# A change to a kernel

A Trainium2 kernel in raw Bass. Each change is traced through the code before it is run; then its result is given, and at the end why.

## The inputs

From the reference program:

~~~python
kernel_name = 'mk_decoder_preln_d1_seqx_r4_f136d1'
~~~

The reference program's inputs, by name, type and shape:

~~~text
x: float32 [4, 512, 256]
ctx_1024: float32 [4, 512, 256]
L0_attn_W_in: float32 [768, 256]
L0_attn_conv_w: float32 [384, 1, 4]
L0_attn_conv_b: float32 [384]
L0_attn_W_g: float32 [768, 384]
L0_attn_b_g: float32 [768]
L0_attn_forget_base: float32 [384]
L0_attn_W_out: float32 [256, 384]
L0_xattn_wq: float32 [256, 256]
L0_xattn_bq: float32 [256]
L0_xattn_wk: float32 [256, 256]
L0_xattn_bk: float32 [256]
L0_xattn_wv: float32 [256, 256]
L0_xattn_bv: float32 [256]
L0_xattn_wo: float32 [256, 256]
L0_xattn_bo: float32 [256]
L0_xattn_pos_bias: float32 [512, 512]
L0_xattn_gamma: float32 [256]
L0_xattn_beta: float32 [256]
L0_xattn_w1: float32 [256, 1024]
L0_xattn_b1: float32 [1024]
L0_xattn_w2: float32 [1024, 256]
L0_xattn_b2: float32 [256]
L0_ffn_wqkv: float32 [2, 256, 1536]
L0_ffn_q_scale: float32 [2, 64]
L0_ffn_k_scale: float32 [2, 64]
L0_ffn_wo: float32 [2, 512, 256]
L0_ffn_ln_g: float32 [2, 256]
L0_ffn_ln_b: float32 [2, 256]
L0_ffn_w1: float32 [2, 256, 1364]
L0_ffn_b1: float32 [2, 1364]
L0_ffn_w2: float32 [2, 682, 256]
L0_ffn_b2: float32 [2, 256]
~~~

## The kernel

This version passes the check below. Parts that the changes do not touch are left out, as marked.

~~~python
from contextlib import ExitStack
import concourse.bass as bass
from concourse import mybir
F32 = mybir.dt.float32
F32R = mybir.dt.float32r
ALU = mybir.AluOpType
ACT = mybir.ActivationFunctionType
AX_X = mybir.AxisListType.X
P = 128
NB, T, D = 4, 512, 256
TT = T // P
NT = NB * TT
KD = D // P
# ... lines 14 to 18 left out
LAYERS, HEADS, DH = 2, 8, 64
INNER = HEADS * DH
KI = INNER // P
# ... lines 22 to 25 left out
WM_PIECE = 356
WM_QUARTER = WM_PIECES * WM_PIECE
WIN_COLS, WG_COLS = KD * 2 * RH, KR * 2 * RH
W1_COLS, W2_COLS = KD * 2 * HID, KH * D
WM_COLS = NB * WM_QUARTER
HFULL = (KH - 1) * P
G_LAST = 64
L_LAST = 64
# ... lines 34 to 39 stand in the diff
BETA_EPS = 1e-6
FAR = 1e30
C_CONVW, C_CONVB, C_BG, C_FB = 0, 12, 15, 21
C_BQ, C_BK, C_BV, C_B1 = 24, 26, 28, 30
NCOL = 38
# ... lines 45 to 48 left out
def build(nc, x, ctx_in, cols_in, rows_in, w_in, w_gate, w_out, wq, wk, wv, wo_x, pos_bias,
          w1_x, w2_x, lcols_in, qk_scale, rope, wqkv, wo_l, wm_l, out):
    with ExitStack() as ctx:
        def sb(name, shape, dt=F32, stack=ctx):
            return stack.enter_context(nc.sbuf_tensor(name, shape, dt))
        def signals(names):
            return [ctx.enter_context(nc.semaphore(n)) for n in names.split()]
        bank = [ctx.enter_context(nc.psum_tensor(f"bank{i}", [P, 512], F32)) for i in range(8)]
        stream = sb("stream", [P, NT, D])
        cols = sb("cols", [P, NCOL])
        ident = sb("ident", [P, P])
        minus_half = sb("minus_half", [P, 2 * HEADS])
        mask = sb("mask", [P, 2 * P])
# ... lines 62 to 69 left out
        inner = sb("inner", [P, NT, D])
        w_stage = sb("w_stage", [P, KD * 3 * INNER])
# ... lines 72 to 74 left out
        wo_sb = sb("wo_sb", [P, KI, D])
# ... lines 76 to 87 left out
        emb = sb("emb", [P, NT, D], stack=st12)
# ... lines 89 to 135 left out
        wqkv_hi = sb("wqkv_hi", [P, KD, 3 * INNER], F32R)
        wqkv_lo = sb("wqkv_lo", [P, KD, 3 * INNER], F32R)
# ... lines 138 to 141 left out
        q_t = sb("q_t", [P, KI, P])
        squares = sb("squares", [P, 2, INNER])
        rot = sb("rot", [P, 4, INNER])
        wm_hi = sb("wm_hi", [P, WM_COLS], F32R)
        wm_lo = sb("wm_lo", [P, WM_COLS], F32R)
        q_tok = sb("q_tok", [P, 2, INNER])
        k_tok = sb("k_tok", [P, 2, INNER])
# ... lines 149 to 152 left out
        v_tok = sb("v_tok", [P, TT, INNER])
# ... lines 154 to 157 left out
        shifted = sb("shifted", [P, TT, P])
        h_t = sb("h_t", [P, KD, T])
        shifts = (shifted, squares[:, 0, :].rearrange("p (t c) -> p t c", c=P))
        st_att = ExitStack()
        rsum_heads = sb("rsum_heads", [P, HEADS, DH], stack=st_att)
# ... lines 163 to 171 stand in the diff
        hidden_lo = sb("hidden_lo", [P, KH - 1, T], F32R)
        (x0_in, xr_in, col_in, w1s_in, wg_in, aft_in, ctx_sem, pos_in, mlp_in) = signals(
            "x0_in xr_in col_in w1s_in wg_in aft_in ctx_sem pos_in mlp_in")
        (pool_ready, fb_step, fb_vec, ready_consts) = signals("pool_ready fb_step fb_vec ready_consts")
# ... lines 176 to 187 left out
        (c_zero, c_tab, c_xs, c_xt, c_xt_out, c_p, c_sq, c_v, c_ss, c_clip, c_rn, c_rq, c_rope, c_add,
         c_kn, c_t, c_kt, c_qt, c_qk, c_tt, c_ex, c_pt, c_pt_out, c_pv, c_ri, c_rb, c_rt, c_rt_out, c_ot_out,
         c_wo, c_res) = signals(
            "c_zero c_tab c_xs c_xt c_xt_out c_p c_sq c_v c_ss c_clip c_rn c_rq c_rope c_add c_kn c_t "
            "c_kt c_qt c_qk c_tt c_ex c_pt c_pt_out c_pv c_ri c_rb c_rt c_rt_out c_ot_out c_wo c_res")
# ... lines 193 to 207 left out
        tiles = lambda b: bass.ts(b, TT) if not isinstance(b, int) else slice(b * TT, (b + 1) * TT)
# ... lines 209 to 212 left out
        def wait_alone(engine, sem, value):
            engine.wait_ge(sem, value)
            if not isinstance(value, int):
                engine.nop(nofuse=True)
        @block.sync
        def _(sp):
# ... lines 219 to 224 left out
            sp.dma_start(stream[:, 2 * TT:NT, :], xv[:, 2 * TT:NT, :]).then_inc(xr_in, 16)
# ... lines 226 to 232 left out
            for i, src in enumerate((wq, wk, wv)):
                sp.dma_start(w_raw[:, i * KD * D:(i + 1) * KD * D], src.rearrange("p k n -> p (k n)"))\
# ... lines 235 to 237 left out
            sp.wait_ge(a_in, 6 * NB)
            sp.dma_start(emb[:, 0:NT - TT, :], cv[:, 0:NT - TT, :]).then_inc(ctx_sem, 16)
            sp.wait_ge(a_full, 6 * NB)
            sp.dma_start(emb[:, NT - TT:NT, :], cv[:, NT - TT:NT, :]).then_inc(ctx_last, 16)
# ... lines 242 to 247 stand in the diff
                sp.dma_start(wo_sb[:, :, :], wo_l[l]).then_inc(wo_in, 16)
            def load_mlp(l, b):
                sp.dma_start(w_stage[:, 0:WM_QUARTER], wm_l[l, :, b * WM_QUARTER:(b + 1) * WM_QUARTER])\
                    .then_inc(wm_in, 16)
            def stack_weights(l):
# ... lines 253 to 255 left out
                for row, src in ((0, hi[0:HLAST + 1, :]), (HLAST + 1, lo[0:FIT, :]), (L_LAST, hi[0:HLAST, :]),
                                 (L_LAST + HLAST, lo[FIT:HLAST, :]), (P - 1, lo[HLAST:HLAST + 1, :])):
                    sp.dma_start(dst[row:row + src.shape[0], :], src).then_inc(w2_stacked, 16)
            def stack_last(m):
                src = last_in[:, :].bitcast(F32)
                sp.wait_ge(d_hi, KH * m + 1)
                sp.dma_start(src[HLAST + 1:L_LAST, :], src[0:FIT, :]).then_inc(d_stacked, 16)
                sp.dma_start(src[L_LAST + HLAST:P - 1, :], src[FIT:HLAST, :]).then_inc(d_stacked, 16)
            def shift(l, b):
                m = l * NB + b
                dst = shifts[b % 2]
                sp.wait_ge(c_res, l * NT + b * TT + TT)
                if b == 1:
                    sp.wait_ge(c_ss, NT * (l + 1))
# ... lines 270 to 298 left out
        def _(pool):
            pool.memset(ident[:, :], 0.0).then_inc(pool_ready, 1)
            pool.memset(minus_half[:, :], -0.5).then_inc(pool_ready, 1)
            pool.memset(raw[:, :, 0:TAPS - 1], 0.0).then_inc(pool_ready, 1)
            pool.memset(mask[:, :], 0.0).then_inc(pool_ready, 1)
            pool.memset(quarter[:, :], 0.25 * (1.0 + BETA_EPS)).then_inc(pool_ready, 1)
            pool.wait_ge(pool_ready, 5)
            pool.affine_select(out=ident[:, :], in_=ident[:, :], compare_op=ALU.not_equal, fill=1.0, base=0,
                               pattern=[[-1, P]], channel_multiplier=1).then_inc(ready_consts, 1)
            pool.affine_select(out=mask[:, :], in_=mask[:, :], compare_op=ALU.is_ge, fill=FAR, base=P,
                               pattern=[[-1, 2 * P]], channel_multiplier=1).then_inc(pool_ready, 1)
            pool.wait_ge(pool_ready, 6)
            pool.affine_select(out=mask[:, :], in_=mask[:, :], compare_op=ALU.is_ge, fill=FAR, base=0,
                               pattern=[[1, 2 * P]], channel_multiplier=-1).then_inc(ready_consts, 1)
            def rstd_of(n):
                wait_alone(pool, n_aggr, 4 * n + 4)
                pool.tensor_scalar(var_eps[:, :], mean_var[:, :, 1], 1.0, LN_EPS, ALU.mult, ALU.add)\
# ... lines 316 to 318 left out
            def round_conv(b):
                for j in range(KR):
# ... lines 321 to 323 left out
                    pool.tensor_scalar(conv_hi[:, j, :], convs[b % 2][:, j, :], 1.0, 0.0, ALU.mult, ALU.add)\
# ... lines 325 to 334 left out
            for k in range(KR):
                raw_k = w_raw[:, WIN_COLS + k * 2 * RH:WIN_COLS + (k + 1) * 2 * RH]
                pool.tensor_scalar(w_gate_hi[:, k, :], raw_k, 1.0, 0.0, ALU.mult, ALU.add).then_inc(wg_hi, 1)
# ... lines 338 to 363 left out
            def add_b2(b):
# ... lines 365 to 367 left out
                pool.tensor_tensor(a_b2[:, :, :], a_tok[:, :, :],
                                   rows[:, R_B2:R_B2 + 1, :].to_broadcast([P, TT, D]), ALU.add).then_inc(b_ab2, 1)
# ... lines 370 to 379 left out
            for i, (hi, lo) in enumerate(pieces):
                pool.tensor_scalar(hi, raw_piece(i, hi), 1.0, 0.0, ALU.mult, ALU.add).then_inc(wx_hi, 1)
# ... lines 382 to 409 left out
            def copy_tile(n, tile, par, batch_done):
                pool.wait_ge(b_res, batch_done)
                if not (isinstance(n, int) and n < 2):
                    wait_alone(pool, c_xt, n - 1)
                pool.tensor_copy(x_tile[:, par, :], inner[:, tile, :]).then_inc(c_xs, 1)
            def rotate(n, par):
                for i, dst in enumerate((q_tok, k_tok)):
                    pool.wait_ge(c_rope, 6 * n + 3 * i + 3)
                    if not (isinstance(n, int) and n < 2):
                        pool.wait_ge(c_t, 2 * n - 2)
                    pool.tensor_tensor(dst[:, par, :], rot[:, 2 * i, :], rot[:, 2 * i + 1, :], ALU.add)\
                        .then_inc(c_add, 1)
            def spread_sums(n):
                pool.wait_ge(c_rt, n)
                wait_alone(pool, c_ri, n + 1)
                pool.tensor_copy(rsum_heads[:, :, :], row_rsum[:, :].unsqueeze(2).to_broadcast([P, HEADS, DH]))\
                    .then_inc(c_rb, 1)
            def rnorm(n, par):
                pool.wait_ge(c_ss, n + 1)
                if not (isinstance(n, int) and n == 0):
# ... lines 430 to 439 left out
            def split_mlp_weights(l, b, piece):
                m = l * NB + b
                src = w_stage[:, piece * WM_PIECE:(piece + 1) * WM_PIECE]
                dst = bass.ds(b * WM_QUARTER + piece * WM_PIECE, WM_PIECE)
                wait_alone(pool, wm_in, 16 * m + 16)
                pool.tensor_copy(wm_hi[:, dst], src).then_inc(wm_copied, 1)
                pool.wait_ge(wm_copied, WM_PIECES * m + piece + 1)
                pool.tensor_tensor(wm_lo[:, dst], src, wm_hi[:, dst].bitcast(F32), ALU.subtract)\
                    .then_inc(wm_split, 1)
            def zero_first(l):
                pool.wait_ge(c_ss, NT * (l + 1))
                pool.memset(shifts[1][0:1, 0, :], 0.0).then_inc(d_zero, 1)
            def last_columns(l):
                pool.wait_ge(wm_split, WM_PIECES * NB * (l + 1))
                for dst, src in ((w1_last_hi, wm_hi), (w1_last_lo, wm_lo)):
                    cols_of = src[:, 0:W1_COLS].bitcast(F32).rearrange("p (k n) -> p k n", k=KD)
                    pool.tensor_copy(dst[:, :, 0:HLAST], cols_of[:, :, HFULL:HID]).then_inc(w1_last, 1)
                    pool.tensor_copy(dst[:, :, G_LAST:G_LAST + HLAST], cols_of[:, :, HID + HFULL:2 * HID])\
                        .then_inc(w1_last, 1)
# ... lines 459 to 469 stand in the diff
                    split_mlp_weights(l, b, w - 1)
            def mlp_rstd(m):
                wait_alone(pool, d_aggr, 4 * m + 4)
                pool.tensor_scalar(var_eps[:, :], mean_var[:, :, 1], 1.0, LN_EPS, ALU.mult, ALU.add)\
# ... lines 474 to 498 left out
            for l in range(LAYERS):
                n0 = l * NT
# ... lines 501 to 511 left out
                if l < LAYERS - 1:
                    for w in range(3):
                        copy_tile(n0 + NT + w, w, w % 2, (l + 1) * NB + 1)
                    for w in range(2):
                        rotate(n0 + NT + w, w)
                        rnorm(n0 + NT + w, w)
            for b in range(NB):
                pool.wait_ge(b_res, NB * LAYERS + b + 1)
                pool.tensor_tensor(stream[:, tiles(b), :], stream[:, tiles(b), :], inner[:, tiles(b), :], ALU.add)\
                    .then_inc(out_sum, 1)
        @block.vector
        def _(dve):
# ... lines 524 to 529 left out
            def norm_apply(n, b, to_inner):
                dve.wait_ge(n_rstd, n + 1)
                for t in range(TT):
# ... lines 533 to 537 left out
                    elif t == TT - 1:
# ... lines 539 to 546 left out
            def conv_taps(b, j):
                dve.wait_ge(a_tap0, 3 * b + j + 1)
                for k in range(1, TAPS):
                    ins = dve.scalar_tensor_tensor(
                        convs[b % 2][:, j, :], raw[:, j, TAPS - 1 - k:TAPS - 1 - k + T],
                        cols[:, C_CONVW + TAPS * j + TAPS - 1 - k:C_CONVW + TAPS * j + TAPS - k],
                        convs[b % 2][:, j, :], ALU.mult, ALU.add)
# ... lines 554 to 567 left out
            def recurrence(b):
# ... lines 569 to 574 left out
                for j in range(KR):
                    dve.wait_ge(a_xs, 3 * b + j + 1)
                    dve.tensor_tensor_scan(scanned[:, j, :], alpha[:, j, :], th_in[:, j, :], 0.0, ALU.mult,
                                           ALU.add).then_inc(a_scan, 1)
# ... lines 579 to 591 left out
            def embed(b, n):
# ... lines 593 to 600 left out
                dve.tensor_tensor(normed[:, :, :], normed[:, :, :], emb[:, tiles(b), :], ALU.add).then_inc(b_emb, 1)
            def keys_values(b):
# ... lines 603 to 610 left out
                for m in range(KD):
                    dve.wait_ge(b_kmax, 4 * b + 2 + m + 1)
                    dve.tensor_scalar(kstat[:, m, 2:3], kstat[:, m, 1:2], cols[:, C_BK + m:C_BK + m + 1], None,
                                      ALU.add).then_inc(b_kbias, 1)
                for m in range(KD):
                    dve.wait_ge(b_full, 6 * b + 2 + m + 1)
                    dve.wait_ge(b_ek, 2 * b + m + 1)
                    dve.scalar_tensor_tensor(ekv[:, m, :], bank[4 + m][:, :], cols[:, C_BV + m:C_BV + m + 1],
                                             ek[:, m, :], ALU.add, ALU.mult).then_inc(b_ekv, 1)
# ... lines 620 to 630 left out
            def lstat(i, s, src, done, of):
                for t in range(TT):
                    dve.wait_ge(done, of + t // 2 + 1)
                    dve.bn_stats(lstats[:, s, t, :], src[:, t, :]).then_inc(l_stats, 1)
# ... lines 635 to 637 left out
            def norm_affine(i, s, src, dst, order, done):
# ... lines 639 to 643 left out
                for t in range(TT):
                    dve.wait_ge(l_mid, 4 * order + t + 1)
                    dve.scalar_tensor_tensor(dst[:, t, :], src[:, t, :], lrstd[:, s, t:t + 1], rows[:, R_BETA, :],
                                             ALU.mult, ALU.add).then_inc(done, 1)
# ... lines 648 to 688 left out
            dve.tensor_tensor(fb_tmp[:, 2, :], fb_tmp[:, 2, :], fb_tmp[:, 0, :], ALU.add).then_inc(fb_vec, 1)
# ... lines 690 to 773 left out
            def tables(l):
                for i in range(4):
                    s = qk_scale_sb[:, l, i // 2, :].unsqueeze(1)
                    sign = (-QK_SCALE, 1.0)[i // 2]
                    src = rope_sb[:, i, :, :]
                    dst = rope_l[:, i, :, :]
                    if i % 2:
                        for lo, other in ((0, DH // 2), (DH // 2, 0)):
                            dve.scalar_tensor_tensor(dst[:, :, lo:lo + DH // 2], src[:, :, lo:lo + DH // 2], sign,
                                                     s[:, :, other:other + DH // 2].to_broadcast([P, TT, DH // 2]),
                                                     ALU.mult, ALU.mult).then_inc(c_tab, 1)
                    else:
                        dve.scalar_tensor_tensor(dst, src, sign, s.to_broadcast([P, TT, DH]), ALU.mult, ALU.mult)\
                            .then_inc(c_tab, 1)
            def rope_products(n, w, i):
                src = bank[i][:, :].rearrange("p (h d) -> p h d", d=DH)
                dve.wait_ge(c_sq, 2 * n + i + 1)
                if not (isinstance(n, int) and n == 0):
                    dve.wait_ge(c_add, 2 * n - 1 + i)
                cos = rope_l[:, 2 * i, w:w + 1, :].to_broadcast([P, HEADS, DH])
                dve.tensor_tensor(rot[:, 2 * i, :].rearrange("p (h d) -> p h d", d=DH), src, cos, ALU.mult)\
                    .then_inc(c_rope, 1)
                rotated = rot[:, 2 * i + 1, :].rearrange("p (h d) -> p h d", d=DH)
                for lo, other in ((0, DH // 2), (DH // 2, 0)):
                    sin = rope_l[:, 2 * i + 1, w:w + 1, lo:lo + DH // 2].to_broadcast([P, HEADS, DH // 2])
                    dve.tensor_tensor(rotated[:, :, lo:lo + DH // 2], src[:, :, other:other + DH // 2], sin,
                                      ALU.mult).then_inc(c_rope, 1)
            def sum_squares(n):
                dve.wait_ge(c_sq, 2 * n + 2)
                dve.wait_ge(c_clip, n)
                dve.tensor_reduce(norms[:, 0, :], squares[:, :, :].rearrange("p i (h d) -> p (i h) d", d=DH), AX_X,
                                  ALU.add).then_inc(c_ss, 1)
            def norm_keys(n, par):
                dve.wait_ge(c_add, 2 * n + 2)
                dve.wait_ge(c_rn, n + 1)
                k = k_tok[:, par, :].rearrange("p (h d) -> p h d", d=DH)
# ... lines 810 to 824 stand in the diff
                dve.wait_ge(c_rb, n)
# ... lines 826 to 832 stand in the diff
                    .then_inc(c_ot_out, 1)
            def att_residual(n, tile):
# ... lines 835 to 859 stand in the diff
                    for i in range(TT):
                        mlp_stats(l * NB, 0, i, 0)
                elif w == 2:
                    mlp_norm(l * NB, 0, 0)
                else:
                    input_low(l * NB)
            def x_low(n, w, src):
                dve.wait_ge(c_xt_out, n + 1)
                columns = slice(w * P, (w + 1) * P)
                dve.tensor_tensor(x_lo[:, :].rearrange("p (c t) -> p c t", t=T + 1)[:, :, columns],
                                  src.rearrange("p (c t) -> p c t", t=P),
                                  x_hi[:, :].bitcast(F32).rearrange("p (c t) -> p c t", t=T + 1)[:, :, columns],
                                  ALU.subtract).then_inc(c_xt_lo, 1)
            def mlp_stats(m, b, t, par):
                dve.wait_ge(landed[par], 32 * (m // 2) + 32)
                for i, src in enumerate((inner[:, b * TT + t, 0:P], shifts[par][:, t, :])):
                    dve.bn_stats(stats[:, t, 6 * i:6 * i + 6], src).then_inc(d_stats, 1)
            def mlp_aggr(m):
                for t in range(TT):
                    wait_alone(dve, d_stats, 8 * m + 2 * t + 2)
                    dve.bn_aggr(mean_var[:, t, :], stats[:, t, :]).then_inc(d_aggr, 1)
            def mlp_norm(m, b, par):
                dve.wait_ge(d_rstd, m + 1)
                dve.wait_ge(d_tp, 2 * m)
                for t in range(TT):
                    for i, src in enumerate((inner[:, b * TT + t, 0:P], shifts[par][:, t, :])):
                        dve.tensor_scalar(normed[:, t, i * P:(i + 1) * P], src, mean_var[:, t, 0:1],
# ... lines 887 to 892 left out
            def split_qkv(l, i):
                for k in range(KD):
                    part = slice(i * INNER, (i + 1) * INNER)
                    dve.wait_ge(wq_hi, 6 * l + 2 * i + k + 1)
                    dve.tensor_tensor(wqkv_lo[:, k, part], w_stage[:, :].rearrange("p (k n) -> p k n", k=KD)[:, k, part],
                                      wqkv_hi[:, k, part].bitcast(F32), ALU.subtract).then_inc(wq_lo, 1)
            def ahead(l, step):
                n0 = l * NT
                if step == 0:
                    tables(l)
                elif step == 1:
                    split_qkv(l, 0)
                elif step == 2:
# ... lines 906 to 908 left out
                elif step == 3:
                    split_qkv(l, 2)
                elif step == 4:
                    dve.wait_ge(c_tab, 6 * l + 6)
                    rope_products(n0, 0, 0)
                elif step == 5:
                    rope_products(n0, 0, 1)
                    sum_squares(n0)
                elif step == 6:
                    norm_keys(n0, 0)
                    rope_products(n0 + 1, 1, 0)
                elif step == 7:
                    rope_products(n0 + 1, 1, 1)
                    sum_squares(n0 + 1)
                else:
                    x_low(n0 + 2, 2, bank[1][:, 0:D])
            def mlp(m, b, l, nxt, par):
# ... lines 926 to 933 left out
                for i, j in enumerate(CHUNKS):
# ... lines 935 to 938 left out
                    dve.scalar_tensor_tensor(hidden[0:r, i % 2, :], up[0:r, :],
                                             lcols[0:r, l, L_B1A + j:L_B1A + j + 1], hidden[0:r, i % 2, :], ALU.add,
# ... lines 941 to 1002 left out
        def _(act):
            def transposed_out(b):
                for c in range(KD):
                    act.wait_ge(a_tp, 2 * b + c + 1)
                    act.activation(t_hi[:, c, :], bank[c][:, :], ACT.Copy).then_inc(a_tp_out, 1)
            def taps(b):
# ... lines 1009 to 1013 left out
                for j in range(KR):
                    src = bank[2 + j % 4]
# ... lines 1016 to 1028 left out
            for half in (1, 0):
                for k in range(KD):
                    part = slice(half * RH, (half + 1) * RH)
                    act.activation(w_in_hi[:, k, part], w_raw[:, 0:WIN_COLS].rearrange("p (k n) -> p k n", k=KD)[:, k, part],
                                   ACT.Copy).then_inc(win_hi, 1)
# ... lines 1034 to 1039 left out
            act.activation(fb_tmp[:, 1, :], fb_tmp[:, 0, :], ACT.Exp, scale=-1.0).then_inc(fb_step, 1)
# ... lines 1041 to 1074 left out
            for t in range(TT):
                act.activation(ew[:, t, :], ew[:, t, :], ACT.Exp, bias=ew_stat[:, t, 1:2]).then_inc(e_exp, 1)
            gates(NB - 1)
            betas(NB - 1)
            def bias_transposed(j):
                act.wait_ge(e_tp, j + 1)
                act.activation(ew_t[:, j, :], bank[6 + j % 2][:, :], ACT.Copy).then_inc(e_tp_out, 1)
            def transposed_emb(b):
                for c in range(KD):
                    act.wait_ge(b_tp, 2 * b + c + 1)
                    act.activation(t_hi[:, c, :], bank[c][:, :], ACT.Copy).then_inc(b_tp_out, 1)
            def exps(b):
                for m in range(KD):
                    act.wait_ge(b_kbias, 2 * b + m + 1)
                    act.activation(ek[:, m, :], bank[2 + m][:, :], ACT.Exp, bias=kstat[:, m, 2:3]).then_inc(b_ek, 1)
                    if m:
                        exp_q(b, 0)
            def exp_q(b, m):
                act.wait_ge(b_full, 6 * b + 4 + m + 1)
                act.activation(eq[:, m, :], bank[m][:, :], ACT.Exp, bias=minus_bq[:, m:m + 1], scale=-1.0)\
                    .then_inc(b_eq, 1)
            def by_token(b):
                for i, dst in enumerate((ek_tok, ek_tok, ekv_tok, ekv_tok)):
                    h = i % 2
                    act.wait_ge(b_tk, 4 * b + i + 1)
                    act.activation(dst[:, 2 * h:2 * h + 2, :],
                                   bank[2 + (2 + i) % 4][:, :].rearrange("p (t d) -> p t d", t=2), ACT.Copy)\
                        .then_inc(b_tk_out, 1)
            def a_transposed(b):
                for c in range(KD):
                    act.wait_ge(b_ta, 2 * b + c + 1)
                    act.activation(a_hi[:, c, :], bank[2 + c][:, :], ACT.Copy).then_inc(b_ta_out, 1)
# ... lines 1107 to 1116 left out
            exps(0)
# ... lines 1118 to 1120 left out
            def mixing(b, norm2):
                exps(b + 1)
# ... lines 1123 to 1133 left out
            def x_transposed(n, w, src):
                act.wait_ge(c_xt, n + 1)
                act.activation(x_hi[:, :].rearrange("p (c t) -> p c t", t=T + 1)[:, :, w * P:(w + 1) * P],
                               src.rearrange("p (c t) -> p c t", t=P), ACT.Copy)\
# ... lines 1138 to 1142 left out
            def values(n, w):
                act.wait_ge(c_p, 3 * n + 3)
                act.activation(v_tok[:, w, :], bank[0][:, :], ACT.Copy).then_inc(c_v, 1)
            def keys(n, w):
                act.wait_ge(c_t, 2 * n + 1)
                act.activation(k_t[:, :, w * P:(w + 1) * P], bank[2][:, :].rearrange("p (c t) -> p c t", t=P),
                               ACT.Copy).then_inc(c_kt, 1)
            def queries(n):
                act.wait_ge(c_t, 2 * n + 2)
                act.activation(q_t[:, :, :], bank[2][:, :].rearrange("p (c t) -> p c t", t=P), ACT.Copy)\
                    .then_inc(c_qt, 1)
# ... lines 1154 to 1208 stand in the diff
                for c in range(KD):
                    act.wait_ge(d_tp, 2 * m + c + 1)
                    act.activation(h_t[:, c, :], bank[c][:, :], ACT.Identity, bias=lcols[:, l, L_B + c:L_B + c + 1],
                                   scale=lcols[:, l, L_G + c:L_G + c + 1]).then_inc(d_tp_out, 1)
            def mlp_rounded(m):
                for c in range(KD):
                    act.wait_ge(d_tp_out, 2 * m + c + 1)
                    act.activation(t_hi[:, c, :], h_t[:, c, :], ACT.Copy).then_inc(d_in_hi, 1)
            def round_qkv(l, i):
                act.wait_ge(wqkv_in, 16 * l + 16)
                for k in range(KD):
                    part = slice(i * INNER, (i + 1) * INNER)
                    act.activation(wqkv_hi[:, k, part], w_stage[:, :].rearrange("p (k n) -> p k n", k=KD)[:, k, part],
                                   ACT.Copy).then_inc(wq_hi, 1)
            def ahead(l, step):
                n0 = l * NT
# ... lines 1225 to 1229 left out
                elif step < 5:
# ... lines 1231 to 1233 left out
                elif step == 5:
                    values(n0, 0)
                    square(n0 + 1, 0)
                    square(n0 + 1, 1)
                    values(n0 + 1, 1)
# ... lines 1239 to 1242 left out
            def mlp(m, l, nxt):
                for i, j in enumerate(CHUNKS):
# ... lines 1245 to 1252 left out
                    act.activation(hi[0:r, :], hidden[0:r, i % 2, :], ACT.Copy).then_inc(d_hi, 1)
# ... lines 1254 to 1258 left out
                elif l < LAYERS - 1:
# ... lines 1260 to 1265 left out
            for l in range(LAYERS):
                n0 = l * NT
# ... lines 1268 to 1272 left out
                for w in range(1, TT):
                    window(n0 + NT - TT + w, w, l, True, w < 3, w < 2, False)
                sums_transposed(n0 + NT - 1)
# ... lines 1276 to 1279 left out
        def _(pe):
            def product(out, terms, first=True, last=True):
                for i, (stationary, moving) in enumerate(terms):
                    ins = pe.matmul(out, stationary, moving, start=(first and i == 0),
                                    stop=(last and i == len(terms) - 1))
                return ins
            def transpose_in(b):
                pe.wait_ge(n_norm, 4 * b + 4)
                for c in range(KD):
                    for t in range(TT):
                        ins = pe.transpose(bank[c][:, t * P:(t + 1) * P], normed[:, t, c * P:(c + 1) * P],
                                           ident[:, :])
# ... lines 1292 to 1389 left out
            def keys_by_token(b):
                for i in range(4):
                    src, h = (ek, ekv)[i // 2], i % 2
# ... lines 1393 to 1422 left out
            def transpose_a(b, last=False):
                pe.wait_ge(a_out, TT * b + TT)
                for c in range(KD):
                    if not last:
                        pe.wait_ge(b_ek, 2 * (b + 1) + c + 1)
                    for t in range(TT):
                        ins = pe.transpose(bank[2 + c][:, t * P:(t + 1) * P], a_tok[:, t, c * P:(c + 1) * P],
                                           ident[:, :])
                    ins.then_inc(b_ta, 1)
            def mlp_up_x(b, nxt):
                pe.wait_ge(b_ta_lo, 2 * b + 2)
                for c in range(KF):
                    if c >= 4:
                        pe.wait_ge(b_relu, KF * b + c - 3)
                    elif nxt and c < 2:
# ... lines 1438 to 1486 left out
            def transpose_x(n, par, dst, free):
# ... lines 1488 to 1490 left out
                for c in range(KD):
                    ins = pe.transpose(dst[:, c * P:(c + 1) * P], x_tile[:, par, c * P:(c + 1) * P], ident[:, :])
                ins.then_inc(c_xt, 1)
            def qkv(n, w, i):
                if i == 0:
                    pe.wait_ge(c_xt_lo, n + 1)
                    pe.wait_ge(c_v, n)
                elif i == 1:
                    pe.wait_ge(c_rope, 6 * n)
                else:
                    pe.wait_ge(c_rope, 6 * n + 3)
                product(bank[i % 2][:, :], [
                    (x[:, k * T + w * P:k * T + (w + 1) * P], m[:, k, i * INNER:(i + 1) * INNER])
                    for k in range(KD)
                    for x, m in ((x_hi, wqkv_hi), (x_hi, wqkv_lo), (x_lo, wqkv_hi))]).then_inc(c_p, 1)
            def transpose_k(n, par, free):
                for sem, v in free:
                    pe.wait_ge(sem, v)
                pe.wait_ge(c_kn, n + 1)
                for c in range(KI):
                    ins = pe.transpose(bank[2][:, c * P:(c + 1) * P], k_tok[:, par, c * P:(c + 1) * P], ident[:, :])
                ins.then_inc(c_t, 1)
            def transpose_q(n, par):
                pe.wait_ge(c_kt, n + 1)
                pe.wait_ge(c_rq, n + 1)
# ... lines 1516 to 1601 stand in the diff
                    for t in range(TT):
                        ins = pe.transpose(bank[c][:, t * P:(t + 1) * P], normed[:, t, c * P:(c + 1) * P],
                                           ident[:, :])
                    ins.then_inc(d_tp, 1)
# ... lines 1606 to 1608 left out
            def mlp_up(m, i):
# ... lines 1610 to 1616 left out
                for g, c0 in enumerate((HID, 0)):
                    if i == 2:
                        pe.wait_ge(d_full, KH * m + 1)
                    elif i > 2:
# ... lines 1621 to 1642 left out
            def ahead(l, step):
                n0 = l * NT
# ... lines 1645 to 1647 left out
                elif step <= 6:
# ... lines 1649 to 1653 left out
                    qkv(n0 + w, w, i)
# ... lines 1655 to 1658 left out
            def mlp(m, l, nxt):
                also = not nxt and l < LAYERS - 1
                for j in range(KH):
                    if j == 1:
                        pe.wait_ge(c_res, NT * (l + 1))
# ... lines 1664 to 1685 left out
            for l in range(LAYERS):
                n0 = l * NT
# ... lines 1688 to 1692 left out
                    pe.wait_ge(b_res, NB * (l + 1))
                window(n0, 0, l, False, True, True, True)
                with pe.Fori(0, NB - 1) as b:
                    for w in range(1, TT + 1):
# ... lines 1697 to 1705 stand in the diff
                pe.wait_ge(c_pt_out, 4 * NT * (l + 1))
                with pe.Fori(0, NB - 1) as b:
                    mlp(l * NB + b, l, True)
                mlp(l * NB + NB - 1, l, False)
# ... lines 1710 to 1714 left out
def kernel(**inputs):
# ... lines 1716 to 1736 left out
    half = np.arange(0, DH, 2, dtype=f32)
    pos = np.arange(T, dtype=f32)
    inv_freq = (f32(1.0) / f32(10000.0) ** (half / f32(DH))).astype(f32)
    freqs = pos[:, None] * inv_freq[None, :]
    freqs = np.concatenate([freqs, freqs], axis=-1)
    base = (half + f32(0.4 * DH)) / f32(1.4 * DH)
# ... lines 1743 to 1774 left out
~~~

## The check

Each version is built for the chip and then run in the instruction-level simulator with its race detector on. The run must end, and the outputs must be finite and agree with the reference within bounds. A version can fail by a data race, a semaphore race, a deadlock, NaN or inf, wrong values, a read of memory that it has not written, or a refusal by the build. The simulator fills memory that was never written with NaN and refuses most reads of bytes that still belong to an earlier tile.

## Change 1, to the kernel above

~~~diff
--- before.py
+++ after.py
@@ -34,6 +34,7 @@
 FIT = L_LAST - HLAST - 1
 CHUNKS = (KH - 1,) + tuple(range(KH - 1))
 W1_GROUPS = 2 * KH - 1
+SCORES = (6, 4)
 BAND = 64
 QK_SCALE = 8.0
 LN_EPS = 1e-5
@@ -163,9 +164,11 @@
         rsum_t = sb("rsum_t", [P, INNER], stack=st_att)
         o_t = sb("o_t", [P, KI, P], stack=st_att)
         k_t = sb("k_t", [P, KI, T], stack=st_att)
-        scores = sb("scores", [P, 2, 2, 2 * P], stack=st_att)
-        probs = sb("probs", [P, 2, 2, 2 * P], stack=st_att)
+        probs = sb("probs", [P, KI, 2, 2 * P], stack=st_att)
         probs_t = sb("probs_t", [P, 2, 4, P], stack=st_att)
+        probs_t_far = w_stage[:, 2 * KD * INNER:4 * KD * INNER // 2 + 2 * 4 * P].rearrange(
+            "p (i c t) -> p i c t", i=2, t=P)
+        probs_ts = [(probs_t, probs_t_far)[i // 2][:, i % 2, :, :] for i in range(KI)]
         st_att.close()
         hidden = sb("hidden", [P, 2, T])
         hidden_hi = sb("hidden_hi", [P, KH - 1, T], F32R)
@@ -242,6 +245,8 @@
             sp.wait_ge(a_xs0, 3 * NB)
             sp.dma_start(w_2[:, :, :], w2_x).then_inc(mlp_in, 16)
             def load_att(l):
+                if l:
+                    sp.wait_ge(c_pv, l * NT)
                 sp.dma_start(w_stage[:, :], wqkv[l].rearrange("p k n -> p (k n)")).then_inc(wqkv_in, 16)
                 if l:
                     sp.wait_ge(c_wo, l * NT)
@@ -459,11 +464,11 @@
             def window(n, t, w, l, b, two, three):
                 if three:
                     copy_tile(n + 3, t + 3, (w + 3) % 2, l * NB + b + 1 if w == 0 else l * NB + b + 2)
+                spread_sums(n)
                 if two:
                     rotate(n + 2, w % 2)
                 elif w == 2:
                     mlp_rstd(l * NB)
-                spread_sums(n)
                 if two:
                     rnorm(n + 2, w % 2)
                 if w:
@@ -810,15 +815,11 @@
                 dve.tensor_tensor(k, k, norms[:, 2, HEADS:2 * HEADS].unsqueeze(2).to_broadcast([P, HEADS, DH]),
                                   ALU.mult).then_inc(c_kn, 1)
             def masked(n, w, i, first=False):
-                u = 4 * n + i
                 nk = 2 * P if w else P
-                if not (isinstance(u, int) and u < 2):
-                    dve.wait_ge(c_ex, 2 * u - 2)
                 wait_alone(dve, c_qk, 2 * n + i // 2 + 1)
                 for e in range(2):
-                    dve.tensor_tensor_reduce(scores[:, i % 2, e, 0:nk],
-                                             bank[6 + e][:, (i % 2) * 2 * P:(i % 2) * 2 * P + nk],
-                                             mask[:, 2 * P - nk:2 * P], 1.0, FAR, ALU.add, ALU.min,
+                    logits = bank[SCORES[i // 2] + e][:, (i % 2) * 2 * P:(i % 2) * 2 * P + nk]
+                    dve.tensor_tensor_reduce(logits, logits, mask[:, 2 * P - nk:2 * P], 1.0, FAR, ALU.add, ALU.min,
                                              row_min[:, w % 2, 2 * i + e:2 * i + e + 1]).then_inc(c_tt, 1)
             def invert_sums(n, w):
                 dve.wait_ge(c_ex, 8 * n + 8)
@@ -826,7 +827,7 @@
                 dve.reciprocal(row_rsum[:, :], row_sum[:, w % 2, :]).then_inc(c_ri, 1)
             def normalise(n):
                 dve.wait_ge(c_rt_out, n + 1)
-                dve.wait_ge(c_pv, 2 * n + 2)
+                dve.wait_ge(c_pv, n + 1)
                 if not (isinstance(n, int) and n == 0):
                     dve.wait_ge(c_wo, n)
                 dve.tensor_tensor(o_t[:, :, :].rearrange("p c t -> p (c t)"), bank[3][:, :], rsum_t[:, :], ALU.mult)\
@@ -835,25 +836,21 @@
                 dve.wait_ge(c_wo, n + 1)
                 dve.tensor_tensor(inner[:, tile, :], inner[:, tile, :], bank[2][:, 0:D], ALU.add).then_inc(c_res, 1)
             def window(n, t, w, l, prev, one, two, three):
-                masked(n, w, 0)
-                masked(n, w, 1)
-                if two:
-                    rope_products(n + 2, (w + 2) % TT, 0)
-                elif w == 2:
-                    mlp_aggr(l * NB)
+                for i in range(KI):
+                    masked(n, w, i)
                 if prev:
                     normalise(n - 1)
                 if one:
                     norm_keys(n + 1, (w + 1) % 2)
-                masked(n, w, 2)
-                masked(n, w, 3)
+                invert_sums(n, w)
+                if two:
+                    rope_products(n + 2, (w + 2) % TT, 0)
+                    rope_products(n + 2, (w + 2) % TT, 1)
+                    sum_squares(n + 2)
+                elif w == 2:
+                    mlp_aggr(l * NB)
                 if prev:
                     att_residual(n - 1, t - 1)
-                if two:
-                    rope_products(n + 2, (w + 2) % TT, 1)
-                invert_sums(n, w)
-                if two:
-                    sum_squares(n + 2)
                 if three:
                     x_low(n + 3, (w + 3) % TT, bank[1][:, 0:D])
                 elif w == 1:
@@ -1154,55 +1151,53 @@
             def exps(n, w, i):
                 u = 4 * n + i
                 nk = 2 * P if w else P
-                act.wait_ge(c_tt, 2 * u + 2)
-                if not (isinstance(n, int) and n == 0 and i < 2):
-                    act.wait_ge(c_pt, u - 1)
+                act.wait_ge(c_tt, 8 * n + 4 * (i // 2) + 4)
+                if not (isinstance(n, int) and n == 0):
+                    act.wait_ge(c_pt, u - KI + 1)
                 for e in range(2):
                     h = 2 * i + e
-                    act.activation(probs[:, i % 2, e, 0:nk], scores[:, i % 2, e, 0:nk], ACT.Exp,
+                    logits = bank[SCORES[i // 2] + e][:, (i % 2) * 2 * P:(i % 2) * 2 * P + nk]
+                    act.activation(probs[:, i, e, 0:nk], logits, ACT.Exp,
                                    bias=row_min[:, w % 2, h:h + 1], scale=-1.0,
                                    accum_out=row_sum[:, w % 2, h:h + 1]).then_inc(c_ex, 1)
             def probs_transposed(n, w, i):
                 u = 4 * n + i
+                src = bank[SCORES[i // 2] + i % 2][:, :].rearrange("p (c t) -> p c t", t=P)
                 act.wait_ge(c_pt, u + 1)
-                if not (isinstance(n, int) and n == 0 and i < 2):
-                    act.wait_ge(c_pv, 2 * n + i // 2)
+                if not (isinstance(n, int) and n == 0):
+                    act.wait_ge(c_pv, n)
                 if w:
-                    act.activation(probs_t[:, i % 2, :, :], bank[4 + i % 2][:, :].rearrange("p (c t) -> p c t", t=P),
-                                   ACT.Copy).then_inc(c_pt_out, 1)
+                    act.activation(probs_ts[i], src, ACT.Copy).then_inc(c_pt_out, 1)
                 else:
-                    act.activation(probs_t[:, i % 2, 0:4:2, :],
-                                   bank[4 + i % 2][:, :].rearrange("p (c t) -> p c t", t=P)[:, 0:4:2, :],
-                                   ACT.Copy).then_inc(c_pt_out, 1)
+                    act.activation(probs_ts[i][:, 0:4:2, :], src[:, 0:4:2, :], ACT.Copy).then_inc(c_pt_out, 1)
             def sums_transposed(n):
                 act.wait_ge(c_rt, n + 1)
                 act.wait_ge(c_ot_out, n)
                 act.activation(rsum_t[:, :], bank[2][:, :], ACT.Copy).then_inc(c_rt_out, 1)
             def window(n, w, l, prev, one, two, three):
+                exps(n, w, 0)
+                exps(n, w, 1)
                 if prev:
                     sums_transposed(n - 1)
+                exps(n, w, 2)
+                exps(n, w, 3)
                 if two:
                     square(n + 2, 0)
-                exps(n, w, 0)
-                exps(n, w, 1)
-                if two:
                     square(n + 2, 1)
-                probs_transposed(n, w, 0)
-                probs_transposed(n, w, 1)
-                exps(n, w, 2)
                 if one:
                     keys(n + 1, (w + 1) % TT)
                 else:
                     mlp_scaled(l * NB, l)
-                exps(n, w, 3)
+                probs_transposed(n, w, 0)
                 if one:
                     queries(n + 1)
+                probs_transposed(n, w, 1)
+                probs_transposed(n, w, 2)
+                probs_transposed(n, w, 3)
+                if two:
+                    values(n + 2, (w + 2) % TT)
                 if three:
                     x_transposed(n + 3, (w + 3) % TT, bank[1][:, 0:D])
-                probs_transposed(n, w, 2)
-                if two:
-                    values(n + 2, (w + 2) % TT)
-                probs_transposed(n, w, 3)
                 if not one:
                     mlp_rounded(l * NB)
             def mlp_scaled(m, l):
@@ -1516,86 +1511,80 @@
                 for c in range(KI):
                     ins = pe.transpose(bank[2][:, c * P:(c + 1) * P], q_tok[:, par, c * P:(c + 1) * P], ident[:, :])
                 ins.then_inc(c_t, 1)
-            def score_pairs(n, w, g):
-                if g == 0:
-                    pe.wait_ge(c_qt, n + 1)
-                if not (isinstance(n, int) and n == 0 and g == 0):
-                    pe.wait_ge(c_tt, 8 * n + 4 * g)
+            def score_pairs(n, w):
+                pe.wait_ge(c_qt, n + 1)
                 k0 = max(w - 1, 0) * P
                 nk = (w + 1) * P - k0
-                for i in (2 * g, 2 * g + 1):
+                for i in range(KI):
+                    if i % 2 == 0 and not (isinstance(n, int) and n == 0):
+                        pe.wait_ge(c_pt_out, 4 * n - 2 + i)
                     for e in range(2):
                         half = slice(e * DH, (e + 1) * DH)
-                        ins = pe.matmul(bank[6 + e][:, (i % 2) * 2 * P:(i % 2) * 2 * P + nk], q_t[half, i, :],
-                                        k_t[half, i, k0:(w + 1) * P], start=True, stop=True)
-                ins.then_inc(c_qk, 1)
+                        ins = pe.matmul(bank[SCORES[i // 2] + e][:, (i % 2) * 2 * P:(i % 2) * 2 * P + nk],
+                                        q_t[half, i, :], k_t[half, i, k0:(w + 1) * P], start=True, stop=True)
+                    if i % 2:
+                        ins.then_inc(c_qk, 1)
             def transpose_probs(n, w, i):
-                u = 4 * n + i
-                pe.wait_ge(c_ex, 2 * u + 2)
-                if not (isinstance(n, int) and n == 0 and i < 2):
-                    pe.wait_ge(c_pt_out, u - 1)
+                pe.wait_ge(c_ex, 8 * n + 4 * (i // 2) + 4)
                 for e in range(2):
                     for k in range(2 if w else 1):
-                        ins = pe.transpose(bank[4 + i % 2][:, (2 * e + k) * P:(2 * e + k + 1) * P],
-                                           probs[:, i % 2, e, k * P:(k + 1) * P], ident[:, :])
+                        ins = pe.transpose(bank[SCORES[i // 2] + i % 2][:, (2 * e + k) * P:(2 * e + k + 1) * P],
+                                           probs[:, i, e, k * P:(k + 1) * P], ident[:, :])
                 ins.then_inc(c_pt, 1)
-            def weigh_values(n, w, g):
-                pe.wait_ge(c_pt_out, 4 * n + 2 * g + 2)
-                if g == 0:
-                    pe.wait_ge(c_v, n + 1)
-                    pe.wait_ge(c_ot_out, n)
+            def weigh_values(n, w):
+                pe.wait_ge(c_pt_out, 4 * n + 4)
+                pe.wait_ge(c_v, n + 1)
+                pe.wait_ge(c_ot_out, n)
                 nk = 2 if w else 1
-                for i in (2 * g, 2 * g + 1):
+                for i in range(KI):
                     for k in range(nk):
                         for e in range(2):
                             h = 2 * i + e
                             ins = pe.matmul(bank[3][e * DH:(e + 1) * DH, i * P:(i + 1) * P],
                                             v_tok[:, w - nk + 1 + k, h * DH:(h + 1) * DH],
-                                            probs_t[:, i % 2, 2 * e + k, :], start=(k == 0), stop=(k == nk - 1))
+                                            probs_ts[i][:, 2 * e + k, :], start=(k == 0), stop=(k == nk - 1))
                 ins.then_inc(c_pv, 1)
-            def transpose_sums(n, last=False):
+            def transpose_sums(n):
                 pe.wait_ge(c_rb, n + 1)
-                if not last:
-                    pe.wait_ge(c_qt, n + 2)
+                if not (isinstance(n, int) and n == 0):
+                    pe.wait_ge(c_res, n)
                 for i in range(KI):
                     ins = pe.transpose(bank[2][:, i * P:(i + 1) * P],
                                        rsum_heads[:, 2 * i:2 * i + 2, :].rearrange("p e d -> p (e d)"), ident[:, :])
                 ins.then_inc(c_rt, 1)
-            def project_o(n):
+            def project_o(n, keyed):
                 pe.wait_ge(c_ot_out, n + 1)
+                if keyed:
+                    pe.wait_ge(c_qt, n + 3)
                 for k in range(KI):
                     ins = pe.matmul(bank[2][:, 0:D], o_t[:, k, :], wo_sb[:, k, :], start=(k == 0), stop=(k == KI - 1))
                 ins.then_inc(c_wo, 1)
             def window(n, w, l, prev, one, two, three):
-                score_pairs(n, w, 0)
+                score_pairs(n, w)
                 if prev:
                     transpose_sums(n - 1)
+                    weigh_values(n - 1, (w - 1) % TT)
                 if two:
                     qkv(n + 2, (w + 2) % TT, 0)
-                if prev:
-                    weigh_values(n - 1, (w - 1) % TT, 1)
-                score_pairs(n, w, 1)
-                if two:
                     qkv(n + 2, (w + 2) % TT, 1)
-                transpose_probs(n, w, 0)
-                transpose_probs(n, w, 1)
-                if prev:
-                    project_o(n - 1)
-                weigh_values(n, w, 0)
                 if one:
-                    transpose_k(n + 1, (w + 1) % 2, [(c_res, n)] if prev else [])
+                    transpose_k(n + 1, (w + 1) % 2, [(c_rt_out, n)] if prev else [])
                 else:
                     pe.wait_ge(c_v, NT * (l + 1))
                     pe.wait_ge(c_rope, 6 * NT * (l + 1))
                     transpose_mlp(l * NB)
-                if two:
-                    qkv(n + 2, (w + 2) % TT, 2)
+                transpose_probs(n, w, 0)
+                transpose_probs(n, w, 1)
                 if one:
                     transpose_q(n + 1, (w + 1) % 2)
                 transpose_probs(n, w, 2)
+                transpose_probs(n, w, 3)
+                if two:
+                    qkv(n + 2, (w + 2) % TT, 2)
                 if three:
                     transpose_x(n + 3, (w + 3) % 2, bank[1][:, 0:D], [(c_rope, 6 * (n + 2) + 6)])
-                transpose_probs(n, w, 3)
+                if prev:
+                    project_o(n - 1, one)
             def transpose_mlp(m):
                 pe.wait_ge(d_norm, 8 * m + 8)
                 for c in range(KD):
@@ -1697,9 +1686,9 @@
                         window(n0 + b * TT + w, w % TT, l, True, True, True, True)
                 for w in range(1, TT):
                     window(n0 + NT - TT + w, w, l, True, w < 3, w < 2, False)
-                transpose_sums(n0 + NT - 1, True)
-                weigh_values(n0 + NT - 1, TT - 1, 1)
-                project_o(n0 + NT - 1)
+                transpose_sums(n0 + NT - 1)
+                weigh_values(n0 + NT - 1, TT - 1)
+                project_o(n0 + NT - 1, False)
                 pe.wait_ge(wm_split, WM_PIECES * NB * (l + 1))
                 pe.wait_ge(w1_last, 4 * (l + 1))
                 pe.wait_ge(w2_stacked, 80 * (l + 1))
~~~

### Trace

1. Hunks in order.
 - H1: constant `SCORES = (6, 4)`, choosing PSUM banks.
 - H2: `scores` removed; `probs` grows to [P, 4, 2, 256]; `probs_t_far` is a view of `w_stage`; `probs_ts` lists four slots.
 - H3: `load_att(l)` gains a wait on `c_pv >= l*NT` for l > 0.
 - H4: Pool `spread_sums` moves ahead of `rotate`/`mlp_rstd`.
 - H5: DVE `masked` works in place in banks 6, 7, 4, 5; its `c_ex` wait goes.
 - H6: `normalise` waits `c_pv >= n+1`.
 - H7: DVE window reordered.
 - H8: ACT `exps`, `probs_transposed` and window: new banks, waits, order.
 - H9: PE `score_pairs`, `transpose_probs`, `weigh_values`, `transpose_sums`, `project_o`, window.
 - H10: the PE tail after the last window.

2. Space and shapes. `scores` was 2*2*256*4 = 4096 bytes per partition; `probs` goes from 4096 to 8192. The sum inside `st_att` is unchanged. `probs_t_far` spans 2*2*512 = 2048 to 2048+1024 = 3072, exactly the end of `w_stage` (2*3*512 = 3072), and 1024 = 2*4*128. `probs_ts[i]` is [P, 4, P] for i = 0..3. Legal.

3. Does the far view collide with other users of `w_stage`? `load_mlp` writes columns 0:WM_QUARTER. WM_PIECES is in a left-out line, but the printed indices fix its range: the call `split_mlp_weights(l, b, w - 1)` under w = 1..3 gives three pieces, 1068 columns, below 2048; even four would give 1424. Disjoint.
 The q/k/v weights fill all 3072 columns. For k = 1, parts 1 and 2 occupy 2048:3072, read by ACT `round_qkv` and DVE `split_qkv`. The first far write follows `c_pt >= 4n+3`, which needs `c_ex`, then `c_tt`, whose `masked` instructions stand behind `split_qkv` on DVE's FIFO queue. The PE wait on `wq_lo` is left out. The write is behind those reads.

4. Does the layer-1 reload race the layer-0 far reads? `sp.wait_ge(c_pv, l * NT)` is 16. `c_pv` now has one increment per n, so 16 means weigh_values(15) finished. ACT's far writes precede it through `c_pt_out`. Closed.
 Could the wait block SP for ever? The same function already waits `c_wo >= 16`, which comes later than `c_pv` 16, so nothing after it on SP was reachable earlier. The delayed wqkv data are consumed only by the layer-1 preparation, after the layer-0 windows.

5. Banks 6, 7, 4, 5 through window n = 5 (w = 1). `score_pairs` waits `c_pt_out` 18 for i = 0 (n = 4 pairs 0, 1 evacuated) and 20 for i = 2 (all four). It writes 6/7 for i = 0, 1 and 4/5 for i = 2, 3; `c_qk` rises after i = 1 and i = 3, to 11 and 12. `masked` i = 0, 1 waits 11, i = 2, 3 waits 12: PE has left the bank pair. `exps` 0, 1 wait `c_tt` 44 = 8*5+4, so DVE is out of 6/7; `exps` 2, 3 wait 48. `transpose_probs` 0, 1 wait `c_ex` 44, 2, 3 wait 48, so ACT is out. `probs_transposed` i waits `c_pt` 20+i+1 while PE's next transpose is in another bank. No bank × quadrant is shared by two engines at once, the case the PSUM page of the Trainium skill calls a collision.

6. Ends. n = 0 skips the `c_pt_out` wait; n = 16 asks 62 and 64, met in layer 0. Before layer windows the mixing or MLP could still be reading banks 4 and 5, which scores now write early. The printed `pe.wait_ge(b_res, NB * (l + 1))` stands before `window(n0, ...)`; its enclosing condition is left out. Where it runs, it precedes the old use of 6/7 as well, and covers all batches' residuals, hence all reads upstream of them.

7. Operand rules. `tensor_tensor_reduce` has one PSUM input, `logits`, and the SBUF `mask`, and an fp32 PSUM output at identical addresses; one PSUM tensor input is the VectorE limit. ACT reads PSUM fp32. Score matmuls for e = 0 and 1 are different row tiles, but go to different banks. For w = 0 only chunks 0 and 2 of each transposed slot are written and read (`2*e + k`, k = 0), so stale score columns are not consumed.

8. SBUF reuse. `probs[:, i]` is rewritten after `c_pt >= u - 3`, the transpose of (n-1, i). `probs_ts[i]` is rewritten after `c_pv >= n`, i.e. weigh_values(n-1). `row_min` and `row_sum` alternate by w % 2: masked(n+2) needs `c_qk` of n+2, which needs `c_pt_out` past exps(n); exps(n+2) sits behind masked(n+2), behind invert_sums(n) on DVE. `v_tok`: weigh_values(n-1) at w = 2 reads slots 0 and 1 while values(n+2) writes slot 0. Does something hold it? ACT has already passed `act.wait_ge(c_pv, n)` in `probs_transposed`, so the read is over.

9. Bank 2 in window n: transpose_sums(n-1), transpose_k(n+1), transpose_q(n+1), project_o(n-1). The first waits `c_res >= n-1` (residual of n-2) and follows `c_qt >= n+1`. transpose_k waits `(c_rt_out, n)`; transpose_q waits `c_kt n+2`; project_o waits `c_qt >= (n-1)+3 = n+2`. In window 1 no project_o preceded, but score_pairs(1) waited `c_qt` 2, so queries(1) has read the bank. In window 15 transpose_k is absent; project_o(14) waits `c_ot_out` 15, which needs `c_rt_out` 15.
 Bank 3: weigh_values(n-1) waits `c_ot_out n-1`; normalise waits `c_pv n`. Banks 0 and 1 keep their `c_v`, `c_rope`, `c_xt_lo` waits.

10. Is there a cycle? Steady window n. PE scores, transposes sums (`c_rb n`, `c_res n-1`, both from window n-1), weighs, runs qkv 0 and 1. DVE masks four, normalise(n-1) needs `c_rt_out n`: ACT reaches it after exps 0, 1, needing only `c_tt 8n+4`. norm_keys(n+1) needs Pool's window n-1. Then PE transpose_k, ACT exps 2, 3, squares, keys; PE transposes 0, 1, then transpose_q after `c_kt`; ACT probs_transposed 0, then queries. PE transposes 2, 3. DVE invert_sums after `c_ex 8n+8`, rope products 0, 1, sum_squares; PE qkv 2 after `c_rope 6(n+2)+3`, transpose_x after 6(n+2)+6, project_o; DVE att_residual after `c_wo n`, x_low last. Every wait points to something already issued or issuable.
 Pool: spread_sums(n) needs invert_sums(n), which now stands before rope_products on DVE, so moving it before `rotate` agrees.

11. Last batch. n = 13 (w = 1): mlp_stats waits on a shift that needs only `c_res` TT. n = 14: DVE invert_sums, mlp_aggr, residual, mlp_norm; Pool spread_sums(14), then mlp_rstd, which needs mlp_aggr; no loop. n = 15: transpose_mlp waits `d_norm` from window 14; ACT mlp_scaled follows exps. Tail: transpose_sums(15) needs `c_rb` 16 and `c_res` 15; weigh_values(15) `c_pt_out` 64; project_o(15, False). DVE's matching tail calls are left out, with normalise's count corrected to n+1.

12. MLP buffers over `st_att`. PE enters `mlp` after weigh_values(15), so hidden writes follow probs reads; in layer 1 exps follow `c_qk` from PE behind the last MLP matmuls. The total size being equal, no later tensor moved.

13. Weighing. No fault is found in the printed lines. The riskiest new access is ACT writing `probs_t_far` in `w_stage` against the layer-1 weight DMA, closed by `sp.wait_ge(c_pv, l * NT)`. Remaining doubt lies in left-out lines. The forecast is that the version should pass.

Verdict before the run: it passes the check (chance of passing: 84 in 100).

### Result

The version passed the check. It also gave the right result on a Trainium2 chip.

## Why change 1 passed

A near version failed with a data race:

~~~text
PsumBankConflict: PSUM bank conflict (core 0): Activation READ(bank6) and the earlier DVE WRITE(bank6) both use PSUM bank 6, partitions 0-31, and nothing orders them: the earlier instruction is DVE instruction #513 and engine Activation is only synchronized with DVE instructions through #512.
[cut]
~~~

From that version to this one:

~~~diff
--- before.py
+++ after.py
@@ -1152,5 +1152,5 @@
                 u = 4 * n + i
                 nk = 2 * P if w else P
-                act.wait_ge(c_tt, 2 * u + 2)
+                act.wait_ge(c_tt, 8 * n + 4 * (i // 2) + 4)
                 if not (isinstance(n, int) and n == 0):
                     act.wait_ge(c_pt, u - KI + 1)
@@ -1553,8 +1553,8 @@
                                        rsum_heads[:, 2 * i:2 * i + 2, :].rearrange("p e d -> p (e d)"), ident[:, :])
                 ins.then_inc(c_rt, 1)
-            def project_o(n, last=False):
+            def project_o(n, keyed):
                 pe.wait_ge(c_ot_out, n + 1)
-                if not last:
-                    pe.wait_ge(c_qt, n + 2)
+                if keyed:
+                    pe.wait_ge(c_qt, n + 3)
                 for k in range(KI):
                     ins = pe.matmul(bank[2][:, 0:D], o_t[:, k, :], wo_sb[:, k, :], start=(k == 0), stop=(k == KI - 1))
@@ -1585,5 +1585,5 @@
                     transpose_x(n + 3, (w + 3) % 2, bank[1][:, 0:D], [(c_rope, 6 * (n + 2) + 6)])
                 if prev:
-                    project_o(n - 1)
+                    project_o(n - 1, one)
             def transpose_mlp(m):
                 pe.wait_ge(d_norm, 8 * m + 8)
@@ -1689,5 +1689,5 @@
                 transpose_sums(n0 + NT - 1)
                 weigh_values(n0 + NT - 1, TT - 1)
-                project_o(n0 + NT - 1, True)
+                project_o(n0 + NT - 1, False)
                 pe.wait_ge(wm_split, WM_PIECES * NB * (l + 1))
                 pe.wait_ge(w1_last, 4 * (l + 1))
~~~

The weak point is the in-place masking: `masked` now rewrites `logits` in PSUM, and pairs 0 and 1 share banks 6 and 7, at column halves `(i % 2) * 2 * P`. DVE runs pair 0 (bank 6, 7), then pair 1 (bank 6, 7). With `2 * u + 2`, `exps` for pair 0 waits for 8n+2, which is only pair 0's two increments. ACT could then read bank 6 while DVE writes pair 1's half of it. The message fits: DVE #513 is likely pair 1, e = 0, and #512 pair 0, e = 1, the last one ACT had synchronized with. `8 * n + 4 * (i // 2) + 4` waits for both pairs sharing the banks.

The deciding rule stands in the message and, in agreement, on the Trainium skill's PSUM page: two engines on one bank and 32-partition quadrant collide when nothing orders them, by the page even at disjoint columns.

The near diff shows a second guard. `project_o(n - 1)` formerly waited for `c_qt` n+1, although transpose_q(n+1) had just written bank 2. `c_qt` n+2 is raised by queries(n+1), which reads that bank. `pe.wait_ge(c_qt, n + 3)` inside `project_o` gives n+2. The printed part of the message does not report this hazard; that line alone is not run.

The trace in hindsight. The forecast was right. Step 5 decided it: at n = 5, `exps` 0 and 1 wait for 44, after both pairs in banks 6 and 7. Step 9 correctly closed bank 2 with `c_qt` n+2. Step 10 is false in "needing only `c_tt 8n+4`": for n > 0 `exps` also waits `act.wait_ge(c_pt, u - KI + 1)`, that is 4n-3 and 4n-2 for i = 0 and 1; these belong to the previous window, so no cycle arises. Step 11's "needs only `c_res` TT" is false for layer 1, where `l * NT + b * TT + TT` is 20, and the rest of `shift` is left out. Steps 3, 6 and 11 leaned on left-out lines; the pass settles those doubts for the simulator, and the separate chip run gave the right result.

To carry over. When an operation is moved in place into PSUM and several work items share a bank, check that the reader on the other engine waits for the last writer of the whole bank and quadrant, not just of its own columns.
